# A change to a kernel

A Trainium2 kernel in raw Bass. Each change is traced through the code before it is run; then its result is given, and at the end why.

## The inputs

From the reference program:

~~~python
kernel_name = 'mk_xattn_ffn_d2_seqx_r4_1a9d7b'
~~~

The reference program's inputs, by name, type and shape:

~~~text
x: float32 [4, 512, 512]
ctx_1024: float32 [4, 512, 256]
L0_xattn_in_proj_w: float32 [512, 256]
L0_xattn_conv_w: float32 [512, 4]
L0_xattn_conv_b: float32 [512]
L0_xattn_x_proj_w: float32 [48, 512]
L0_xattn_dt_proj_w: float32 [512, 16]
L0_xattn_dt_proj_b: float32 [512]
L0_xattn_A_log: float32 [512, 16]
L0_xattn_D: float32 [512]
L0_ffn_gate_weight: float32 [64, 512]
L0_ffn_gate_up_proj: float32 [64, 384, 512]
L0_ffn_down_proj: float32 [64, 512, 192]
L0_ffn_similarity: float32 [64, 64]
L1_xattn_Wq: float32 [512, 2048]
L1_xattn_Wk: float32 [256, 2048]
L1_xattn_Wv: float32 [256, 2048]
L1_xattn_Wo: float32 [2048, 512]
L1_xattn_gq: float32 [128]
L1_xattn_gk: float32 [128]
L1_ffn_w1: float32 [2048, 512]
L1_ffn_w2: float32 [512, 2048]
~~~

## The kernel

This version passes the check below. Parts that the changes do not touch are left out, as marked.

~~~python
import concourse.bass as bass
from concourse import mybir
from contextlib import ExitStack
FP32 = mybir.dt.float32
F32R = mybir.dt.float32r
BF16 = mybir.dt.bfloat16
I32 = mybir.dt.int32
U32 = mybir.dt.uint32
ALU = mybir.AluOpType
ACT = mybir.ActivationFunctionType
AX = mybir.AxisListType
P = 128
BATCH, SEQ, DM = 4, 512, 512
ST = SEQ // P
NT = BATCH * ST
EPS = 1e-5
# ... lines 17 to 20 left out
DS = 16
DR = 16
TAPS = 4
G = 2
NG = DS // G
NE, TOPK, SELK, THRESH = 64, 8, 4, 0.5
FI = 192
KD = DM // P
WS = 4
MAXT = BATCH * SEQ * TOPK // P + NE
MINT = BATCH * SEQ * TOPK // P
FILLS, FILL, FILL_Y = BATCH * NG // 2 - 1, 14, 5
T_END, T_PAIRS = P, P + NE
EB = (NE - 1).bit_length()
NH, HD = 16, 128
KVS = BATCH * (SEQ // P) * (NH * HD // DM)
DF = 2048
KF = DF // P
FN = DM * DF // P
MAGIC = 1.5 * 2.0 ** 23
# ... lines 41 to 45 left out
def wait(eng, sem, value):
    if not isinstance(value, int) or value > 0:
        eng.wait_ge(sem, value)
def words(x):
    return x.bitcast(FP32)
# ... lines 51 to 61 left out
class Pipe:
    def __init__(self, nc, ctx):
        self.nc, self.ctx = nc, ctx
    def sb(self, name, shape, dt=FP32):
        return self.ctx.enter_context(self.nc.sbuf_tensor(name, shape, dt))
    def ps(self, name, shape, dt=FP32):
        return self.ctx.enter_context(self.nc.psum_tensor(name, shape, dt))
    def sem(self, name):
        return self.nc.alloc_semaphore(name)
def make_constants(nc, c):
    const_made = c.const_made
    with nc.Block() as block:
        @block.gpsimd
        def _(pool):
            pool.memset(c.ident[:, :], 0.0).then_inc(const_made, 1)
            pool.memset(c.power[:, :], -0.5)
# ... lines 78 to 84 stand in the diff
        bn6, bn2 = p.sb(f"{tag}_bn6", [P, NT, 6]), p.sb(f"{tag}_bn2", [P, NT, 2])
        vare = p.sb(f"{tag}_vare", [P, NT])
        stats_made, aggregated = p.sem(f"{tag}_stats_made"), p.sem(f"{tag}_aggregated")
        eps_added, rooted = p.sem(f"{tag}_eps_added"), p.sem(f"{tag}_rooted")
        @block.sync
        def _(sp):
            for out, in_, sem in loads:
# ... lines 92 to 114 stand in the diff
        p = Pipe(nc, ctx)
        block = ctx.enter_context(nc.Block())
# ... lines 117 to 128 left out
        pos = p.sb("pos", [P, EC, SEQ])
# ... lines 130 to 134 left out
        x_loaded = p.sem("x_loaded")
# ... lines 136 to 293 left out
        block = ctx.enter_context(nc.Block())
# ... lines 295 to 353 left out
        def _(pool):
            with pool.Fori(0, BATCH) as b:
                with pool.Fori(0, NG // 2) as n2:
                    for par in range(2):
                        pool_waits(pool, c, bc_loaded[par], (b * (NG // 2) + n2) * 32 + 32)
                        for ec in range(EC):
                            q = (b * NG + n2 * 2 + par) * EC + ec
                            pool_waits(pool, c, scanned, q + 1)
                            pool_waits(pool, c, product_made, q + 1)
                            pool.tensor_tensor(out=b_u[:, ec % 2, :, :],
                                               in0=m.du[:, ds1(b * EC + ec), :].broadcast_to([P, G, SEQ]),
                                               in1=bc[:, par, 0, :, :], op=ALU.mult).then_inc(input_made, 1)
# ... lines 366 to 442 left out
        block = ctx.enter_context(nc.Block())
        w_gate = p.sb("w_gate", [P, KD, NE])
        xn_t = p.sb("xn_t", [P, 2, KD, P])
        ps_xt = [p.ps(f"ps_xt{i}", [P, KD * P]) for i in range(2)]
        ps_l = [p.ps(f"ps_l{i}", [P, NE]) for i in range(2)]
        gate_loaded, normed = p.sem("gate_loaded"), p.sem("normed")
# ... lines 449 to 456 left out
        def _(pool):
            for i, (src, out, here) in enumerate(pieces):
                pool_waits(pool, c, kv_high, i + 1)
                pool.tensor_tensor(out=out[1], in0=src, in1=out[0], op=ALU.subtract)
        @block.sync
        def _(sp):
            sp.dma_start(w_gate[:, :, :], d["gate_w"].rearrange("(k p) e -> p k e", p=P)).then_inc(gate_loaded, 16)
            sp.dma_start(m.sim[:, :], d["similarity"]).then_inc(m.sim_loaded, 16)
        @block.vector
        def _(dve):
            with dve.Fori(0, NT) as t:
                row = lambda x: x[:, ds1(t), :].rearrange("p a l -> p (a l)")
                dve.tensor_scalar(out=row(m.xn), in0=row(c.X), scalar1=c.rstd[:, ds1(t)],
                                  scalar2=c.nbias[:, ds1(t)], op0=ALU.mult, op1=ALU.add).then_inc(normed, 1)
# ... lines 471 to 510 left out
        block = ctx.enter_context(nc.Block())
# ... lines 512 to 514 left out
        ones = p.sb("ones", [P, P], BF16)
        before = p.sb("before", [P, P], BF16)
# ... lines 517 to 531 left out
        cnt_i, tiles = p.sb("cnt_i", [P, NE], I32), p.sb("tiles", [P, NE])
# ... lines 533 to 555 left out
        def _(sp):
            for s in range(KVS):
                b, t, hg = kv_step(s)
                sp.wait_ge(v_kept, s + 1)
                sp.dma_start(m.v_dram[b, t, hg, :, :], v_out[s % VB][:, :]).then_inc(v_stored[s % VB], 16)
            for i in range(VB):
                sp.wait_ge(v_stored[i], 16 * len(range(i, KVS, VB)))
# ... lines 563 to 581 left out
        def _(act):
            act.wait_ge(shifted, 1)
            act.activation(m.logits[:, :, :], m.logits[:, :, :], ACT.Exp).then_inc(exp_done, 1)
            for s in range(KVS):
                act.wait_ge(v_made, s + 1)
                if s >= VB:
                    act.wait_ge(v_stored[s % VB], 16 * (s // VB))
                act.activation(v_out[s % VB][:, :], ps_v[s % VB][:, :], ACT.Copy).then_inc(v_kept, 1)
# ... lines 590 to 592 left out
            def link(ins):
                n[0] += 1
                ins.then_inc(dve_step, 1)
                dve.wait_ge(dve_step, n[0])
# ... lines 597 to 734 left out
def dispatch(nc, c, m, d):
    with ExitStack() as ctx:
        p = Pipe(nc, ctx)
        block = ctx.enter_context(nc.Block())
        N = NH * HD
        KB, TB = 6, 2
        raw = [p.sb(f"kv_raw{i}", [P, N]) for i in range(2)]
# ... lines 742 to 755 left out
        half, slope = p.sb("kv_half", [P, NH], I32), p.sb("kv_slope", [P, NH])
        @block.sync
        def _(sp):
            for j in range(KC):
                sp.dma_start(raw[j][:, :], d["w_k"][j * P:(j + 1) * P, :]).then_inc(raw_loaded[j], 16)
            with nc.allow_non_contiguous_dma(reason="one value a partition"):
                sp.dma_start(g_q[:, :], d["g_q"].rearrange("(p a) -> p a", a=1)).then_inc(gains, 16)
                sp.dma_start(g_k[:, :], d["g_k"].rearrange("(p a) -> p a", a=1)).then_inc(gains, 16)
            for s in range(KVS):
                b, t, hg = kv_step(s)
                sp.wait_ge(k_kept, s + 1)
                sp.dma_start(m.k_dram[b, t, hg, :, :], k_out[:, s % ST, :]).then_inc(k_stored[s % ST], 16)
            for i in range(ST):
                sp.wait_ge(k_stored[i], 16 * KVS // ST)
        @block.gpsimd
        def _(pool):
            for t in range(NT):
                for k in range(TOPK):
                    pool.indirect_dma_start(m.rows_dram, bass.IndirectOffsetOnAxis(ap=m.pos[:, k, t:t + 1], axis=0),
                                            m.xn[:, t, :], None).then_inc(sent, 16)
            pool.wait_ge(sent, 16 * NT * TOPK)
# ... lines 777 to 817 left out
            def link(ins):
                n[0] += 1
                ins.then_inc(rooted, 1)
                dve.wait_ge(rooted, n[0])
            def root(t):
                x, y = ssum[:, t % 2, :], rs[:, t % 2, :]
                link(dve.tensor_scalar(out=x, in0=x, scalar1=HD * EPS, scalar2=None, op0=ALU.add))
                link(dve.tensor_scalar(out=half[:, :], in0=x.bitcast(I32), scalar1=1, scalar2=None,
                                       op0=ALU.logical_shift_right))
                link(dve.tensor_scalar(out=y.bitcast(I32), in0=half[:, :], scalar1=-1.0, scalar2=float(0x5f3759df),
                                       op0=ALU.mult, op1=ALU.add))
                for _ in range(3):
                    link(dve.scalar_tensor_tensor(out=slope[:, :], in0=y, scalar=-0.5, in1=y, op0=ALU.mult,
                                                  op1=ALU.mult))
                    link(dve.tensor_tensor(out=slope[:, :], in0=slope[:, :], in1=x, op=ALU.mult))
                    link(dve.scalar_tensor_tensor(out=y, in0=slope[:, :], scalar=1.5, in1=y, op0=ALU.add,
                                                  op1=ALU.mult))
            def normalize(s):
                t, j = s // ST, s % ST
                wait(dve, k_turned, s - ST + 1)
                dve.tensor_tensor(out=by_head(k_n[:, j, :]), in0=by_head(ps_k[s % KB][:, :]),
                                  in1=rs[:, t % 2, j * ST:(j + 1) * ST].rearrange("p (h n) -> p h n", n=1)
                                  .broadcast_to([P, ST, HD]), op=ALU.mult).then_inc(k_normed, 1)
# ... lines 841 to 856 left out
def experts(nc, c, m, d):
    with ExitStack() as ctx:
        p = Pipe(nc, ctx)
        block = ctx.enter_context(nc.Block())
# ... lines 861 to 873 left out
        ps_o = [p.ps(f"ps_o{i}", [P, DM]) for i in range(2)]
# ... lines 875 to 878 left out
        y_stored = [p.sem("y_stored0"), p.sem("y_stored1")]
        ended = p.sem("ended")
# ... lines 881 to 886 stand in the diff
        silu_made = p.sem("silu_made")
        hid_made = p.sem("hid_made")
# ... lines 889 to 895 left out
        def _(pool):
            def load_raw(e, slot):
                pool.dma_start(raw_gu[slot][:, :], d["gate_up"][ds1(e), :, :].rearrange("a p f -> (a p) f"))\
                    .then_inc(raw_loaded[slot], 16)
            def load_down(e, slot):
                pool.dma_start(w_dn[:, slot, :, :].rearrange("p k f -> p (k f)"),
                               d["down"][ds1(e), :, :].rearrange("a p f -> (a p) f")).then_inc(dn_loaded[slot], 16)
# ... lines 903 to 994 left out
        def _(pe):
# ... lines 996 to 1016 left out
            def turn_hidden(i, par):
                pe.wait_ge(hid_made, i + 3)
                pe.wait_ge(hid_t_made, i + 1)
                for k in range(2):
                    tr = pe.transpose(ps_h[par][:, k * P:(k + 1) * P],
# ... lines 1022 to 1032 left out
            np = pairs(pe)
# ... lines 1034 to 1048 left out
        def _(act):
            act.sem_inc(rows_high, 2)
            def keep_rows(i, par):
                act.wait_ge(rows_turned, i + 1)
                act.wait_ge(gu_made, i + 1)
                act.activation(rows_t[par][0][:, :, :].rearrange("p k l -> p (k l)"), ps_x[par][:, :],
                               ACT.Copy).then_inc(rows_high, 1)
            def silu(i, par):
# ... lines 1057 to 1071 stand in the diff
                dve.sem_inc(s, 2)
            def low_rows(i, par):
                dve.wait_ge(rows_high, i + 3)
                flat = lambda x: x[:, :, :].rearrange("p k l -> p (k l)")
                dve.tensor_tensor(out=flat(rows_t[par][1]), in0=ps_x[par][:, :], in1=flat(rows_t[par][0]),
                                  op=ALU.subtract).then_inc(rows_low, 1)
# ... lines 1078 to 1091 left out
            np = pairs(dve)
            low_rows(0, 0)
# ... lines 1094 to 1237 stand in the diff
        block = ctx.enter_context(nc.Block())
        HG = 4
        U = 2 * HG
        NPP = BATCH * NH // U
        NU = BATCH * NH
        w_q = p.sb("w_q", [P, 2, 2, KD, HD], F32R)
        w_o = p.sb("w_o", [P, 2, HG, 2, DM], F32R)
        x_t = p.sb("x_t", [P, 2, 2, KD, SEQ], F32R)
# ... lines 1246 to 1250 left out
        o_t = halves("o_t", [P, 2, HG, SEQ])
        prob = p.sb("prob", [P, ST, SEQ])
        q_sq = p.sb("q_sq", [P, SEQ])
        q_ms, q_rs = p.sb("q_ms", [P, ST]), p.sb("q_rs", [P, 2, ST])
        ones = p.sb("a_ones", [P, 1])
        RING, PER = 4, TOPK * ST
        got = p.sb("got_row", [P, RING, DM])
        xn = p.sb("a_xn_row", [P, DM])
        bn6, bn2, vare = p.sb("a_bn6", [P, 6]), p.sb("a_bn2", [P, 2]), p.sb("a_vare", [P, 1])
        arrived = [p.sem(f"a_arrived{i}") for i in range(RING)]
# ... lines 1261 to 1272 stand in the diff
        q_made, q_high, q_low = p.sem("q_made"), p.sem("q_high"), p.sem("q_low")
        qsum_made, q_mean, q_rooted = p.sem("qsum_made"), p.sem("q_mean"), p.sem("q_rooted")
# ... lines 1275 to 1286 left out
        def arriving(u, i):
# ... lines 1288 to 1290 left out
            return b * PER + n, (b + 1) * ST + n // TOPK, n % TOPK
        def token_tile(u, lag):
            b, k = u // NH, u % NH - lag
# ... lines 1294 to 1308 stand in the diff
                             m.wq_dram[u % NH, :, :, :, :].rearrange("p a k l -> p (a k l)"))\
                    .then_inc(wq_loaded[u % 2], 16)
# ... lines 1311 to 1319 left out
            def load_o(g):
                wait(sp, y_made, ST * (g - 1))
                sp.dma_start(words(w_o[:, g % 2, :, :, :]),
# ... lines 1323 to 1329 stand in the diff
            for u in range(NU):
                if u + 2 < NU:
                    load_q(u + 2)
                    load_kv(u + 2)
                if u % HG == 0:
                    load_o(u // HG)
        @block.tensor
        def _(pe):
# ... lines 1338 to 1345 left out
            def both(x, f):
                return f(x[0]), f(x[1])
            def moving(b, half, i):
                return x_t[:, ds1(b & 1), half, i, :].rearrange("p a l -> p (a l)")
# ... lines 1350 to 1356 stand in the diff
                                     for i in range(KD)]).then_inc(q_made, 1)
            def q_sums(pp, k):
# ... lines 1359 to 1364 left out
            def scores(pp, k, qt):
# ... lines 1366 to 1371 left out
                product(ps_s[qt % 2][:, :], [(both(q_t, lambda x: x[:, par, qt * P:(qt + 1) * P]),
                                              both(k_t, lambda x: x[:, par, :]))]).then_inc(s_made, 1)
            def turn(pp, k, qt):
# ... lines 1375 to 1377 left out
                for kt in range(ST):
                    tr = pe.transpose(ps_p[qt % 2][:, kt * P:(kt + 1) * P], prob[:, qt, kt * P:(kt + 1) * P],
# ... lines 1380 to 1389 left out
            def output(pp, grp, t):
                g = pp * 2 + grp
                if t == 0:
                    pe.wait_ge(wo_loaded[grp], 16 * (pp + 1))
                    pe.wait_ge(o_low, HG * g + HG)
# ... lines 1395 to 1400 left out
            def turn_token(pp, k):
                u = pp * U + k
                tok = token_tile(u, 2)
                if tok:
                    pe.wait_ge(t_normed, tok[0] + 1)
                    wait(pe, y_added, u - HG)
                    wait(pe, t_low, tok[0])
                    for i in range(KD):
                        tr = pe.transpose(ps_y[:, i * P:(i + 1) * P], xn[:, i * P:(i + 1) * P], c.ident[:, :])
                    tr.then_inc(t_turned, 1)
                    tokens_turned[0] = tok[0] + 1
# ... lines 1412 to 1417 stand in the diff
            def unit(pe, pp, k):
                nxt = (pp, k + 1) if k + 1 < U else (pp + 1, 0)
# ... lines 1420 to 1442 left out
        def x_part(t, half):
            return x_t[:, t // ST % 2, half, :, t % ST * P:(t % ST + 1) * P]
        @block.scalar
        def _(act):
            def copy(out, in_, sem, **kw):
                act.activation(out, in_, ACT.Copy, **kw).then_inc(sem, 1)
# ... lines 1449 to 1464 left out
            def exponent(pp, k, qt):
# ... lines 1466 to 1468 left out
                act.activation(prob[:, qt, :], ps_s[qt % 2][:, :], ACT.Exp, scale=q_rs[:, k % 2, qt:qt + 1],
                               bias=neg[:, qt:qt + 1], accum_out=den[:, qt:qt + 1]).then_inc(exp_done, 1)
            def turned(pp, k, qt):
# ... lines 1472 to 1484 left out
            def token_part(pp, k):
                tok = token_tile(pp * U + k, 2)
                if tok:
                    act.wait_ge(t_turned, tok[0] + 1)
                    b = tok[1] // ST
                    wait(act, q_made, NH * (b - 1))
                    copy(x_part(tok[1], 0), ps_y[:, :].rearrange("p (k l) -> p k l", k=KD), t_high)
# ... lines 1492 to 1497 stand in the diff
                if more:
                    k_part(*nxt)
# ... lines 1500 to 1515 left out
        def _(pool):
            def waits(sem, value):
                pool_waits(pool, c, sem, value)
# ... lines 1519 to 1528 left out
            def q_root(pp, k):
                u = pp * U + k
                waits(q_mean, u + 1)
                pool.tensor_tensor(out=q_rs[:, k % 2, :], in0=q_ms[:, :], in1=c.power[:, 0:ST], op=ALU.pow)\
                    .then_inc(q_rooted, 1)
            def normalize(pp, k, qt):
                u = pp * U + k
                waits(rden_made, u * 2 + qt // 2 + 1)
                pool.tensor_scalar(out=prob[:, qt, :], in0=prob[:, qt, :], scalar1=rden[:, qt:qt + 1], scalar2=1.0,
                                   op0=ALU.mult, op1=ALU.mult).then_inc(p_normed, 1)
            def gather(pp, k, i):
                piece = arriving(pp * U + k, i)
                if piece:
                    g, t, kk = piece
                    wait(pool, added, g - RING + 1)
                    pool.indirect_dma_start(got[:, g % RING, :], None, m.y_dram,
                                            bass.IndirectOffsetOnAxis(ap=m.pos[:, kk, t:t + 1], axis=0))\
                        .then_inc(arrived[g % RING], 16)
            def token_root(pp, k):
                tok = token_tile(pp * U + k, 1)
                if tok:
                    waits(t_eps, tok[0] + 1)
# ... lines 1551 to 1556 stand in the diff
                q_root(0, 0)
            def unit(pool, pp, k):
# ... lines 1559 to 1575 left out
        def _(dve):
            def low(out, ps, hi, waits_for, count, sem):
                dve.wait_ge(waits_for, count)
                dve.tensor_tensor(out=out, in0=ps, in1=hi, op=ALU.subtract).then_inc(sem, 1)
# ... lines 1580 to 1630 left out
            def token_stats(pp, k):
                tok = token_tile(pp * U + k, 0)
                if tok:
                    n, t = tok
                    dve.wait_ge(added, (n + 1) * TOPK)
                    dve.bn_stats(bn6[:, :], c.X[:, t, :]).then_inc(t_stats, 1)
                    dve.wait_ge(t_stats, n + 1)
                    dve.bn_aggr(bn2[:, :], bn6[:, :]).then_inc(t_aggregated, 1)
# ... lines 1639 to 1642 left out
            def token_norm(pp, k):
                tok = token_tile(pp * U + k, 1)
                if tok:
                    n, t = tok
                    dve.wait_ge(t_rooted, n + 1)
                    dve.scalar_tensor_tensor(out=c.nbias[:, t:t + 1], in0=bn2[:, 0:1], scalar=-1.0,
                                             in1=c.rstd[:, t:t + 1], op0=ALU.mult, op1=ALU.mult).then_inc(t_biased, 1)
                    dve.wait_ge(t_biased, n + 1)
                    wait(dve, t_turned, n)
                    dve.tensor_scalar(out=xn[:, :], in0=c.X[:, t, :], scalar1=c.rstd[:, t:t + 1],
                                      scalar2=c.nbias[:, t:t + 1], op0=ALU.mult, op1=ALU.add).then_inc(t_normed, 1)
            def token_part(pp, k):
                tok = token_tile(pp * U + k, 2)
                if tok:
# ... lines 1657 to 1662 stand in the diff
                nxt, more = ((pp, k + 1) if k + 1 < U else (pp + 1, 0)), not is_last(pp, k)
                maxima(pp, k, 0)
# ... lines 1665 to 1692 left out
def feed_forward(nc, c, m):
    with ExitStack() as ctx:
        p = Pipe(nc, ctx)
        block = ctx.enter_context(nc.Block())
        ident = p.sb("ident_b", [P, P], BF16)
# ... lines 1698 to 1700 left out
        hf = [p.sb(f"hf{i}", [P, DF]) for i in range(2)]
        hq = [p.sb(f"hq{i}", [P, DF], BF16) for i in range(2)]
# ... lines 1703 to 1709 left out
        step = p.sem("ff_step")
        xq_made, xq_turned, xq_kept = p.sem("xq_made"), p.sem("xq_turned"), p.sem("xq_kept")
        h_made, gelu_made = p.sem("h_made"), p.sem("gelu_made")
        hq_made, hq_turned, hq_kept = p.sem("hq_made"), p.sem("hq_turned"), p.sem("hq_kept")
# ... lines 1714 to 1763 left out
        def _(act):
            def ahead(t, par):
# ... lines 1766 to 1769 left out
                wait(act, hq_made, t - 1)
                wait(act, hq_half_made, t - 1)
                for n in range(4):
                    act.wait_ge(h_made, t * 4 + n + 1)
                    act.activation(hf[par][:, n * SEQ:(n + 1) * SEQ], ps_h[n][:, :], ACT.Gelu,
                                   scale=stat[:, par, 2:3]).then_inc(gelu_made, 1)
            def behind(t, par):
                wait(act, y_made, t)
                for i in range(2):
                    act.wait_ge(hq_turned, t * 2 + i + 1)
                    act.activation(hq_t[:, i * 8:(i + 1) * 8, :].rearrange("p k l -> p (k l)"), ps_t[i][:, :],
                                   ACT.Copy).then_inc(hq_kept, 1)
            def shift(t, par):
                act.wait_ge(h_scaled, t + 1)
                act.activation(hf[par][:, :], hf[par][:, :], ACT.Copy, scale=stat[:, par, 4:5], bias=MAGIC)\
# ... lines 1785 to 1787 left out
        def _(pool):
            def part(t, par):
# ... lines 1790 to 1797 stand in the diff
            def link(t, n, ins):
                ins.then_inc(step, 1)
                dve.wait_ge(step, n + 1)
            def scales(t, n, x, s, w_step):
                link(t, n, dve.tensor_reduce(s[:, 0:1], x, AX.X, ALU.max, apply_absolute_value=True))
                link(t, n + 1, dve.tensor_scalar(out=s[:, 0:1], in0=s[:, 0:1], scalar1=EPS, scalar2=1.0 / QMAX,
                                                 op0=ALU.max, op1=ALU.mult))
                link(t, n + 2, dve.reciprocal(s[:, 1:2], s[:, 0:1]))
                link(t, n + 3, dve.tensor_scalar(out=s[:, 2:3], in0=s[:, 0:1], scalar1=w_step, scalar2=None,
                                                 op0=ALU.mult))
# ... lines 1808 to 1850 left out
def program(nc, d, out, stages=STAGES):
    with ExitStack() as ctx:
        p = Pipe(nc, ctx)
        c = Holder()
        c.X = p.sb("X", [P, NT, DM])
        c.ident = p.sb("ident", [P, P])
        c.power = p.sb("power", [P, P])
        c.rstd = p.sb("rstd", [P, NT])
        c.nbias = p.sb("nbias", [P, NT])
        c.w_step = p.sb("w_step", [P, 2])
        c.ternary_dram = [nc.dram_tensor(f"ternary{i}_dram", [P, FN], BF16, kind="Internal").ap() for i in range(2)]
# ... lines 1862 to 1864 left out
        with nc.cleanup_on_exit(), ExitStack() as ssm:
# ... lines 1866 to 1875 left out
            m.y_dram = nc.dram_tensor("y_dram", [(MINT + FILLS * FILL_Y) * P, DM], FP32, kind="Internal").ap()
            assert min(m.rows_dram.shape[0], m.y_dram.shape[0]) >= (MAXT + 2) * P
            m.bc_dram = nc.dram_tensor("bc_dram", [BATCH, 2 * DS, SEQ], FP32, kind="Internal").ap()
            ssm_inputs(nc, c, m, d)
            norm_statistics(nc, c, "n0")
# ... lines 1881 to 1887 stand in the diff
            m.wo_dram = scratch("wo_dram", [NH, P, 2, DM])
            moe = ctx.enter_context(ExitStack())
            q = Pipe(nc, moe)
            m.pos = q.sb("pos_row", [P, TOPK, NT], U32)
            m.weight = q.sb("weight", [P, NT, TOPK])
            m.table = q.sb("table", [1, T_PAIRS + 1], I32)
            with nc.cleanup_on_exit():
                with ExitStack() as first:
                    q = Pipe(nc, first)
                    m.xn = q.sb("xn", [P, NT, DM])
# ... lines 1898 to 1902 left out
                    with ExitStack() as raws:
# ... lines 1904 to 1907 left out
                        norm_statistics(nc, c, "n1", [
                            (m.raw_wv[:, :, :], d["w_v"].rearrange("(k p) n -> p k n", p=P), m.wv_here),
                            (m.raw_ctx[:, :, :].rearrange("p b (k l) -> p (b k) l", k=KC),
                             d["ctx_t"].rearrange("(b k p) l -> p (b k) l", p=P, k=KC), m.ctx_here)])
                        router_logits(nc, c, m, d)
# ... lines 1913 to 1923 stand in the diff
            m.w1q = p.sb("w1q", [P, KD, DF], BF16)
            m.w2q = p.sb("w2q", [P, KF, DM], BF16)
            m.w_here = [nc.alloc_semaphore("w1_here"), nc.alloc_semaphore("w2_here")]
            loads = [(w[:, :, :].rearrange("p k n -> p (k n)"), c.ternary_dram[i], m.w_here[i])
                     for i, w in enumerate((m.w1q, m.w2q))]
            norm_statistics(nc, c, "n3", loads)
            feed_forward(nc, c, m)
        store_output(nc, c, out)
def store_output(nc, c, out):
    stored = nc.alloc_semaphore("stored")
    with nc.Block() as block:
        @block.sync
        def _(sp):
            sp.dma_start(out.rearrange("(t p) n -> p t n", p=P), c.X[:, :, :]).then_inc(stored, 16)
            sp.wait_ge(stored, 16)
# ... lines 1939 to 1973 left out
~~~

## The check

Each version is built for the chip and then run in the instruction-level simulator with its race detector on. The run must end, and the outputs must be finite and agree with the reference within bounds. A version can fail by a data race, a semaphore race, a deadlock, NaN or inf, wrong values, a read of memory that it has not written, or a refusal by the build. The simulator fills memory that was never written with NaN and refuses most reads of bytes that still belong to an earlier tile.

## Change 1, to the kernel above

~~~diff
--- before.py
+++ after.py
@@ -78,7 +78,7 @@
             pool.wait_ge(const_made, 1)
             pool.affine_select(out=c.ident[:, :], in_=c.ident[:, :], compare_op=ALU.not_equal, fill=1.0,
                                base=0, pattern=[[-1, P]], channel_multiplier=1).then_inc(const_made, 1)
-def norm_statistics(nc, c, tag, loads=(), tiles=NT):
+def norm_statistics(nc, c, tag, loads=()):
     with ExitStack() as ctx:
         p = Pipe(nc, ctx)
         block = ctx.enter_context(nc.Block())
@@ -92,23 +92,23 @@
                 sp.dma_start(out, in_).then_inc(sem, 16)
         @block.vector
         def _(dve):
-            with dve.Fori(0, tiles) as t:
+            with dve.Fori(0, NT) as t:
                 dve.bn_stats(bn6[:, ds1(t), :].rearrange("p a b -> p (a b)"),
                              c.X[:, ds1(t), :].rearrange("p a b -> p (a b)")).then_inc(stats_made, 1)
-            dve.wait_ge(stats_made, tiles)
-            for t in range(tiles):
+            dve.wait_ge(stats_made, NT)
+            for t in range(NT):
                 aggr = dve.bn_aggr(bn2[:, t, :], bn6[:, t, :])
             aggr.then_inc(aggregated, 1)
             dve.wait_ge(aggregated, 1)
-            dve.tensor_scalar(out=vare[:, 0:tiles], in0=bn2[:, 0:tiles, 1], scalar1=EPS, scalar2=None,
+            dve.tensor_scalar(out=vare[:, 0:NT], in0=bn2[:, 0:NT, 1], scalar1=EPS, scalar2=None,
                               op0=ALU.add).then_inc(eps_added, 1)
             dve.wait_ge(rooted, 1)
-            dve.scalar_tensor_tensor(out=c.nbias[:, 0:tiles], in0=bn2[:, 0:tiles, 0], scalar=-1.0, in1=c.rstd[:, 0:tiles],
+            dve.scalar_tensor_tensor(out=c.nbias[:, 0:NT], in0=bn2[:, 0:NT, 0], scalar=-1.0, in1=c.rstd[:, 0:NT],
                                      op0=ALU.mult, op1=ALU.mult)
         @block.gpsimd
         def _(pool):
             pool.wait_ge(eps_added, 1)
-            pool.tensor_tensor(out=c.rstd[:, 0:tiles], in0=vare[:, 0:tiles], in1=c.power[:, 0:tiles],
+            pool.tensor_tensor(out=c.rstd[:, 0:NT], in0=vare[:, 0:NT], in1=c.power[:, 0:NT],
                                op=ALU.pow).then_inc(rooted, 1)
 def ssm_inputs(nc, c, m, d):
     with ExitStack() as ctx:
@@ -881,6 +881,24 @@
         raw_w = p.sb("raw_aw", [P, 2, DM])
         out_w = p.sb("out_aw", [P, 2, 2, DM], F32R)
         aw_loaded, aw_high, aw_low, aw_stored = (p.sem(x) for x in ("aw_loaded", "aw_high", "aw_low", "aw_stored"))
+        CH, RS, AHEAD = 1024, 4, NE // 2 - 1
+        NC = FN // CH
+        raw_ff, tern = p.sb("raw_ff", [P, RS, CH]), p.sb("tern", [P, 2, CH], BF16)
+        part, sums, totals = p.sb("ff_part", [P, 2 * NC]), p.sb("ff_sums", [P, 2]), p.sb("ff_totals", [P, 2])
+        every, scale = p.sb("ff_every", [P, 2 * P]), p.sb("ff_scale", [P, 2])
+        ff_loaded = [p.sem(f"ff_loaded{i}") for i in range(RS)]
+        abs_made, sums_made, sums_stored, every_loaded = (p.sem(x) for x in ("abs_made", "sums_made", "sums_stored",
+                                                                             "every_loaded"))
+        scale_step, scale_made = p.sem("scale_step"), p.sem("scale_made")
+        ff_scaled, ff_clipped, tern_made, tern_stored = (p.sem(x) for x in ("ff_scaled", "ff_clipped", "tern_made",
+                                                                            "tern_stored"))
+        def ff_chunk(n):
+            i, k = n // NC % 2, n % NC
+            if i == 0:
+                per = DF // CH
+                return (d["w1"][k // per * P:(k // per + 1) * P, k % per * CH:(k % per + 1) * CH], None)
+            per = CH // DM
+            return (d["w2"][k * per * P:(k + 1) * per * P, :].rearrange("(k p) n -> p k n", p=P), per)
         rows_turned = p.sem("rows_turned")
         rows_high, rows_low = p.sem("rows_high"), p.sem("rows_low")
         gu_made = p.sem("gu_made")
@@ -1057,15 +1075,66 @@
                 act.wait_ge(gu_made, i + 3)
                 act.wait_ge(hid_made, i + 1)
                 act.activation(silu_g[par][:, :], ps_gu[par][:, 0:FI], ACT.Silu).then_inc(silu_made, 1)
+            def load_ff(n):
+                if n >= 2 * NC + RS:
+                    act.wait_ge(tern_made, n - 2 * NC - RS + 1)
+                elif n >= RS:
+                    act.wait_ge(abs_made, n - RS + 1)
+                src, parts = ff_chunk(n)
+                to = raw_ff[:, n % RS, :]
+                act.dma_start(to.rearrange("p (k n) -> p k n", k=parts) if parts else to, src)\
+                    .then_inc(ff_loaded[n % RS], 16)
+            def absolute(n):
+                act.wait_ge(ff_loaded[n % RS], n // RS * 16 + 16)
+                act.activation(tern[:, n % 2, :], raw_ff[:, n % RS, :], ACT.Abs, accum_out=part[:, n:n + 1])\
+                    .then_inc(abs_made, 1)
+            def scaled(q):
+                n = 2 * NC + q
+                act.wait_ge(scale_made, 1)
+                act.wait_ge(ff_loaded[n % RS], n // RS * 16 + 16)
+                act.activation(raw_ff[:, n % RS, :], raw_ff[:, n % RS, :], ACT.Copy, scale=scale[:, q // NC:q // NC + 1],
+                               bias=MAGIC).then_inc(ff_scaled, 1)
+            def store_ff(q):
+                act.wait_ge(tern_made, q + 1)
+                act.dma_start(c.ternary_dram[q // NC][:, q % NC * CH:(q % NC + 1) * CH], tern[:, q % 2, :])\
+                    .then_inc(tern_stored, 16)
+            def ternary(j, par):
+                a, q = 2 * (j - 2) + par, j - AHEAD + 2 * NC
+                if j < 2:
+                    load_ff(2 * j + par)
+                elif a - 2 >= 0 and a - 2 < 2 * NC:
+                    load_ff(a - 2 + RS)
+                if 0 <= a < 2 * NC:
+                    absolute(a)
+                if j == NC + 4 and par == 0:
+                    act.wait_ge(sums_made, 1)
+                    act.dma_start(m.sums_dram.rearrange("a (p i) -> (a p) i", p=P), sums[:, :]).then_inc(sums_stored, 16)
+                if j == NC + 5 and par == 0:
+                    act.wait_ge(sums_stored, 16)
+                    act.dma_start(every[:, :], m.sums_dram.broadcast_to([P, 2 * P])).then_inc(every_loaded, 16)
+                if q >= 0 and par == 0:
+                    scaled(q)
+                if q >= 1 and par == 1:
+                    store_ff(q - 1)
+                    if q - 1 + RS < 2 * NC:
+                        load_ff(2 * NC + q - 1 + RS)
             np = pairs(act)
             keep_rows(0, 0)
             silu(0, 0)
             keep_rows(1, 1)
-            with act.Fori(0, np) as j:
+            def both(j, also):
                 for par in range(2):
                     i = j * 2 + par
                     silu(i + 1, 1 - par)
                     keep_rows(i + 2, par)
+                    if also:
+                        ternary(j, par)
+            for j in range(AHEAD):
+                both(j, True)
+            store_ff(2 * NC - 1)
+            with act.Fori(AHEAD, np) as j:
+                both(j, False)
+            act.wait_ge(tern_stored, 2 * NC * 16)
         @block.vector
         def _(dve):
             for s in (hid_made, hid_t_made, y_made, rows_low):
@@ -1094,144 +1163,49 @@
             hidden(0, 0)
             low_rows(1, 1)
             keep_hidden(0, 0)
-            with dve.Fori(0, np) as j:
+            steps = [0]
+            def link(ins):
+                steps[0] += 1
+                ins.then_inc(scale_step, 1)
+                dve.wait_ge(scale_step, steps[0])
+            def ternary(j, par):
+                q = j - AHEAD + 2 * NC
+                if j == NC + 3 and par == 0:
+                    dve.wait_ge(abs_made, 2 * NC)
+                    dve.tensor_reduce(sums[:, :], part[:, :].rearrange("p (i n) -> p i n", i=2), AX.X, ALU.add)\
+                        .then_inc(sums_made, 1)
+                if j == NC + 6 and par == 0:
+                    dve.wait_ge(every_loaded, 16)
+                    link(dve.tensor_reduce(totals[:, :], every[:, :].rearrange("p (q i) -> p i q", i=2), AX.X, ALU.add))
+                    link(dve.tensor_scalar(out=totals[:, :], in0=totals[:, :], scalar1=1.0 / (P * FN), scalar2=EPS,
+                                           op0=ALU.mult, op1=ALU.max))
+                    link(dve.reciprocal(scale[:, :], totals[:, :]))
+                    dve.sem_inc(scale_made, 1)
+                    link(dve.reciprocal(c.w_step[:, :], scale[:, :]))
+                if q >= 0:
+                    x = raw_ff[:, q % RS, :]
+                    if par == 0:
+                        dve.wait_ge(ff_scaled, q + 1)
+                        dve.tensor_scalar(out=x, in0=x, scalar1=MAGIC - 1.0, scalar2=MAGIC + 1.0, op0=ALU.max,
+                                          op1=ALU.min).then_inc(ff_clipped, 1)
+                    else:
+                        dve.wait_ge(ff_clipped, q + 1)
+                        wait(dve, tern_stored, 16 * (q - 1))
+                        dve.tensor_scalar(out=tern[:, q % 2, :], in0=x, scalar1=-MAGIC, scalar2=None, op0=ALU.add)\
+                            .then_inc(tern_made, 1)
+            def both(j, also):
                 for par in range(2):
                     i = j * 2 + par
                     hidden(i + 1, 1 - par)
                     low_rows(i + 2, par)
                     keep_out(i, j, par)
                     keep_hidden(i + 1, 1 - par)
-def combine(nc, c, m, d):
-    with ExitStack() as ctx:
-        p = Pipe(nc, ctx)
-        block = ctx.enter_context(nc.Block())
-        got = p.sb("got", [P, 2 * TOPK, DM])
-        arrived = [p.sem(f"arrived{i}") for i in range(2 * TOPK)]
-        added = p.sem("added")
-        raw = [p.sb(f"raw{i}", [P, FN]) for i in range(2)]
-        ternary = [p.sb(f"ternary{i}", [P, FN], BF16) for i in range(2)]
-        part, sums = p.sb("part", [P, 2]), p.sb("sums", [P, 2])
-        ones = p.sb("ones_f", [P, P])
-        scale = p.sb("w_scale", [P, 2])
-        ps_sum = p.ps("ps_sum", [P, 2])
-        loaded = [p.sem("raw_loaded0"), p.sem("raw_loaded1")]
-        ternary_made, stored = p.sem("ternary_made"), p.sem("ternary_stored")
-        ones_made, step, totals = p.sem("ones_made"), p.sem("wq_step"), p.sem("totals")
-        part_made = [p.sem("part_made0"), p.sem("part_made1")]
-        @block.sync
-        def _(sp):
-            sp.dma_start(raw[0][:, :].rearrange("p (k n) -> p k n", k=KD),
-                         d["w1"].rearrange("(k p) n -> p k n", p=P)).then_inc(loaded[0], 16)
-            sp.dma_start(raw[1][:, :].rearrange("p (k n) -> p k n", k=KF),
-                         d["w2"].rearrange("(k p) n -> p k n", p=P)).then_inc(loaded[1], 16)
-            for i in range(2):
-                sp.wait_ge(ternary_made, i + 1)
-                sp.dma_start(c.ternary_dram[i], ternary[i][:, :]).then_inc(stored, 16)
-            sp.wait_ge(stored, 32)
-        @block.scalar
-        def _(act):
-            for i in range(2):
-                act.wait_ge(loaded[i], 16)
-                act.activation(ternary[i][:, :], raw[i][:, :], ACT.Abs, accum_out=part[:, i:i + 1])\
-                    .then_inc(part_made[i], 1)
-        @block.tensor
-        def _(pe):
-            pe.wait_ge(ones_made, 1)
-            pe.wait_ge(part_made[0], 1)
-            pe.wait_ge(part_made[1], 1)
-            pe.matmul(ps_sum[:, :], ones[:, :], part[:, :], start=True, stop=True).then_inc(totals, 1)
-        @block.gpsimd
-        def _(pool):
-            pool.memset(ones[:, :], 1.0).then_inc(ones_made, 1)
-            for t in range(ST):
-                for k in range(TOPK):
-                    n, slot = t * TOPK + k, (t % 2) * TOPK + k
-                    if t >= 2:
-                        pool.wait_ge(added, n - 2 * TOPK + 1)
-                    pool.indirect_dma_start(got[:, slot, :], None, m.y_dram,
-                                            bass.IndirectOffsetOnAxis(ap=m.pos[:, k, t:t + 1], axis=0))\
-                        .then_inc(arrived[slot], 16)
-        @block.vector
-        def _(dve):
-            n_steps = [0]
-            def link(ins):
-                n_steps[0] += 1
-                ins.then_inc(step, 1)
-                dve.wait_ge(step, n_steps[0])
-            def scales():
-                dve.wait_ge(totals, 1)
-                link(dve.tensor_scalar(out=sums[:, :], in0=ps_sum[:, :], scalar1=1.0 / (P * FN), scalar2=EPS,
-                                       op0=ALU.mult, op1=ALU.max))
-                link(dve.reciprocal(scale[:, :], sums[:, :]))
-                link(dve.reciprocal(c.w_step[:, :], scale[:, :]))
-            def quantize(i, stage):
-                if stage == 0:
-                    link(dve.tensor_scalar(out=raw[i][:, :], in0=raw[i][:, :], scalar1=scale[:, i:i + 1], scalar2=1.0,
-                                           op0=ALU.mult, op1=ALU.min))
-                if stage == 1:
-                    link(dve.tensor_scalar(out=raw[i][:, :], in0=raw[i][:, :], scalar1=-1.0, scalar2=MAGIC,
-                                           op0=ALU.max, op1=ALU.add))
-                if stage == 2:
-                    dve.tensor_scalar(out=ternary[i][:, :], in0=raw[i][:, :], scalar1=-MAGIC, scalar2=None,
-                                      op0=ALU.add).then_inc(ternary_made, 1)
-            for t in range(ST):
-                for k in range(TOPK):
-                    n, slot = t * TOPK + k, (t % 2) * TOPK + k
-                    dve.wait_ge(arrived[slot], 16 * (t // 2 + 1))
-                    if k:
-                        dve.wait_ge(added, n)
-                    dve.scalar_tensor_tensor(out=c.X[:, t, :], in0=got[:, slot, :],
-                                             scalar=m.weight[:, t, k:k + 1], in1=c.X[:, t, :],
-                                             op0=ALU.mult, op1=ALU.add).then_inc(added, 1)
-            scales()
-            for i in range(2):
-                for stage in range(3):
-                    quantize(i, stage)
-def turn_tokens(nc, c, m, d):
-    with ExitStack() as ctx:
-        p = Pipe(nc, ctx)
-        block = ctx.enter_context(nc.Block())
-        xn = p.sb("a_xn", [P, ST, DM])
-        xn_t = p.sb("a_xn_t", [P, 2, KD, SEQ], F32R)
-        ps_xt = [p.ps(f"ps_at{i}", [P, KD * P]) for i in range(2)]
-        normed, turned = p.sem("a_normed"), p.sem("a_turned")
-        kept, kept_low = p.sem("a_kept"), p.sem("a_kept_low")
-        stored = p.sem("a_stored")
-        @block.sync
-        def _(sp):
-            sp.wait_ge(kept_low, ST)
-            sp.dma_start(m.x_dram[:, :], words(xn_t[:, :, :, :].rearrange("p a k l -> p (a k l)"))).then_inc(stored, 16)
-            sp.wait_ge(stored, 16)
-        @block.tensor
-        def _(pe):
-            for t in range(ST):
-                pe.wait_ge(normed, t + 1)
-                wait(pe, kept_low, t - 1)
-                for k in range(KD):
-                    tr = pe.transpose(ps_xt[t % 2][:, k * P:(k + 1) * P], xn[:, t, k * P:(k + 1) * P],
-                                      c.ident[:, :])
-                tr.then_inc(turned, 1)
-        def part(t, half):
-            return xn_t[:, half, :, t * P:(t + 1) * P]
-        @block.scalar
-        def _(act):
-            for t in range(ST):
-                act.wait_ge(turned, t + 1)
-                act.activation(part(t, 0), ps_xt[t % 2][:, :].rearrange("p (k l) -> p k l", k=KD), ACT.Copy)\
-                    .then_inc(kept, 1)
-        @block.vector
-        def _(dve):
-            def normalize(t):
-                dve.tensor_scalar(out=xn[:, t, :], in0=c.X[:, t, :], scalar1=c.rstd[:, t:t + 1],
-                                  scalar2=c.nbias[:, t:t + 1], op0=ALU.mult, op1=ALU.add).then_inc(normed, 1)
-            normalize(0)
-            normalize(1)
-            for t in range(ST):
-                if t + 2 < ST:
-                    normalize(t + 2)
-                dve.wait_ge(kept, t + 1)
-                dve.tensor_tensor(out=part(t, 1), in0=ps_xt[t % 2][:, :].rearrange("p (k l) -> p k l", k=KD),
-                                  in1=part(t, 0), op=ALU.subtract).then_inc(kept_low, 1)
+                    if also:
+                        ternary(j, par)
+            for j in range(AHEAD):
+                both(j, True)
+            with dve.Fori(AHEAD, np) as j:
+                both(j, False)
 def attention(nc, c, m, d):
     with ExitStack() as ctx:
         p = Pipe(nc, ctx)
@@ -1261,12 +1235,16 @@
         added, t_stats, t_aggregated, t_eps = (p.sem(x) for x in ("a_added", "t_stats", "t_aggregated", "t_eps"))
         t_rooted, t_biased, t_normed = p.sem("t_rooted"), p.sem("t_biased"), p.sem("t_normed")
         t_turned, t_high, t_low = p.sem("t_turned"), p.sem("t_high"), p.sem("t_low")
+        f_bn6, f_bn2, f_vare = p.sb("f_bn6", [P, ST, 6]), p.sb("f_bn2", [P, ST, 2]), p.sb("f_vare", [P, ST])
+        f_arrived = [p.sem(f"f_arrived{i}") for i in range(2 * TOPK)]
+        f_added, f_stats, f_aggregated, f_eps = (p.sem(x) for x in ("f_added", "f_stats", "f_aggregated", "f_eps"))
+        f_rooted, f_biased, f_normed = p.sem("f_rooted"), p.sem("f_biased"), p.sem("f_normed")
+        f_turned, f_high, f_low = p.sem("f_turned"), p.sem("f_high"), p.sem("f_low")
         high, neg, den, rden = (p.sb(x, [P, ST]) for x in ("high", "neg", "a_den", "rden"))
         ps_s = [p.ps(f"ps_s{i}", [P, SEQ]) for i in range(2)]
         ps_p = [p.ps(f"ps_p{i}", [P, SEQ]) for i in range(2)]
         ps_q, ps_b = p.ps("ps_q", [P, SEQ]), p.ps("ps_b", [P, ST])
         ps_o, ps_y = p.ps("ps_o", [P, SEQ]), p.ps("ps_yo", [P, DM])
-        x_loaded = p.sem("xt_loaded")
         wq_loaded, wo_loaded = [p.sem("wq_loaded0"), p.sem("wq_loaded1")], [p.sem("wo_loaded0"), p.sem("wo_loaded1")]
         kv_loaded = [p.sem("kv_loaded0"), p.sem("kv_loaded1")]
         k_high, k_low, v_high, v_low = (p.sem(x) for x in ("k_high", "k_low", "v_high", "v_low"))
@@ -1294,15 +1272,15 @@
             if b + 1 >= BATCH or k not in STATS:
                 return None
             return b * ST + STATS.index(k), (b + 1) * ST + STATS.index(k)
+        def first_slot(t, k):
+            return words(o_t[t % 2][:, k // HG, k % HG, :])
+        first_banks = [ps_s[0], ps_s[1], ps_p[0], ps_p[1]]
         def is_last(pp, k):
             return isinstance(pp, int) and pp * U + k == NU - 1
         def is_first(pp, k):
             return isinstance(pp, int) and pp * U + k == 0
         @block.sync
         def _(sp):
-            def load_x():
-                sp.dma_start(words(x_t[:, 0, :, :, :].rearrange("p a k l -> p (a k l)")), m.x_dram[:, :])\
-                    .then_inc(x_loaded, 16)
             def load_q(u):
                 wait(sp, q_made, u - 1)
                 sp.dma_start(words(w_q[:, u % 2, :, :, :].rearrange("p a k l -> p (a k l)")),
@@ -1323,7 +1301,6 @@
                              m.wo_dram[g % HG * HG:(g % HG + 1) * HG, :, :, :].rearrange("h p a n -> p h a n"))\
                     .then_inc(wo_loaded[g % 2], 16)
             load_q(0)
-            load_x()
             load_kv(0)
             load_q(1)
             load_kv(1)
@@ -1350,7 +1327,7 @@
             def q_product(pp, k):
                 u, b, par = pp * U + k, pp // 2, k % 2
                 pe.wait_ge(wq_loaded[par], 16 * (pp * (U // 2) + k // 2 + 1))
-                pe.wait_ge(x_loaded, 16)
+                pe.wait_ge(f_low, ST)
                 wait(pe, t_low, ST * b)
                 wait(pe, q_low, u)
                 product(ps_q[:, :], [((w_q[:, par, 0, i, :], w_q[:, par, 1, i, :]), (moving(b, 0, i), moving(b, 1, i)))
@@ -1412,6 +1389,12 @@
             def before(pp, k):
                 return (pp, k - 1) if k else (pp - 1, U - 1)
             def prologue(pe):
+                for t in range(ST):
+                    pe.wait_ge(f_normed, t + 1)
+                    for i in range(KD):
+                        tr = pe.transpose(first_banks[t][:, i * P:(i + 1) * P], prob[:, t, i * P:(i + 1) * P],
+                                          c.ident[:, :])
+                    tr.then_inc(f_turned, 1)
                 pe.wait_ge(consts, 1)
                 q_product(0, 0)
                 q_sums(0, 0)
@@ -1492,6 +1475,9 @@
             def prologue(act):
                 k_part(0, 0)
                 v_part(0, 0)
+                for t in range(ST):
+                    act.wait_ge(f_turned, t + 1)
+                    copy(x_part(t, 0), first_banks[t][:, :].rearrange("p (k l) -> p k l", k=KD), f_high)
                 q_part(0, 0)
             def unit(act, pp, k):
                 nxt, more = ((pp, k + 1) if k + 1 < U else (pp + 1, 0)), not is_last(pp, k)
@@ -1551,6 +1537,20 @@
                     pool.tensor_tensor(out=c.rstd[:, tok[1]:tok[1] + 1], in0=vare[:, :], in1=c.power[:, 0:1],
                                        op=ALU.pow).then_inc(t_rooted, 1)
             def prologue(pool):
+                def root(t):
+                    waits(f_eps, t + 1)
+                    pool.tensor_tensor(out=c.rstd[:, t:t + 1], in0=f_vare[:, t:t + 1], in1=c.power[:, 0:1],
+                                       op=ALU.pow).then_inc(f_rooted, 1)
+                for t in range(ST):
+                    for k in range(TOPK):
+                        if t >= 2:
+                            pool.wait_ge(f_added, (t - 2) * TOPK + k + 1)
+                        pool.indirect_dma_start(first_slot(t, k), None, m.y_dram,
+                                                bass.IndirectOffsetOnAxis(ap=m.pos[:, k, t:t + 1], axis=0))\
+                            .then_inc(f_arrived[t % 2 * TOPK + k], 16)
+                    if t:
+                        root(t - 1)
+                root(ST - 1)
                 pool.memset(ones[:, :], 1.0).then_inc(consts, 1)
                 k_part(0, 0)
                 v_part(0, 0)
@@ -1657,6 +1657,40 @@
                     n, t = tok
                     low(x_part(t, 1), ps_y[:, :].rearrange("p (k l) -> p k l", k=KD), x_part(t, 0), t_high, n + 1, t_low)
             def prologue(dve):
+                def combine(t):
+                    for k in range(TOPK):
+                        n = t * TOPK + k
+                        dve.wait_ge(f_arrived[t % 2 * TOPK + k], 16 * (t // 2 + 1))
+                        if k:
+                            dve.wait_ge(f_added, n)
+                        dve.scalar_tensor_tensor(out=c.X[:, t, :], in0=first_slot(t, k), scalar=m.weight[:, t, k:k + 1],
+                                                 in1=c.X[:, t, :], op0=ALU.mult, op1=ALU.add).then_inc(f_added, 1)
+                    dve.wait_ge(f_added, (t + 1) * TOPK)
+                    dve.bn_stats(f_bn6[:, t, :], c.X[:, t, :]).then_inc(f_stats, 1)
+                    dve.wait_ge(f_stats, t + 1)
+                    dve.bn_aggr(f_bn2[:, t, :], f_bn6[:, t, :]).then_inc(f_aggregated, 1)
+                    dve.wait_ge(f_aggregated, t + 1)
+                    dve.tensor_scalar(out=f_vare[:, t:t + 1], in0=f_bn2[:, t, 1:2], scalar1=EPS, scalar2=None,
+                                      op0=ALU.add).then_inc(f_eps, 1)
+                def norm(t):
+                    dve.wait_ge(f_rooted, t + 1)
+                    dve.scalar_tensor_tensor(out=c.nbias[:, t:t + 1], in0=f_bn2[:, t, 0:1], scalar=-1.0,
+                                             in1=c.rstd[:, t:t + 1], op0=ALU.mult, op1=ALU.mult).then_inc(f_biased, 1)
+                    dve.wait_ge(f_biased, t + 1)
+                    dve.tensor_scalar(out=prob[:, t, :], in0=c.X[:, t, :], scalar1=c.rstd[:, t:t + 1],
+                                      scalar2=c.nbias[:, t:t + 1], op0=ALU.mult, op1=ALU.add).then_inc(f_normed, 1)
+                def low_part(t):
+                    low(x_part(t, 1), first_banks[t][:, :].rearrange("p (k l) -> p k l", k=KD), x_part(t, 0),
+                        f_high, t + 1, f_low)
+                for t in range(ST):
+                    combine(t)
+                    if t >= 1:
+                        norm(t - 1)
+                    if t >= 2:
+                        low_part(t - 2)
+                norm(ST - 1)
+                low_part(ST - 2)
+                low_part(ST - 1)
                 q_part(0, 0)
                 q_mean_part(0, 0)
             def unit(dve, pp, k):
@@ -1790,8 +1824,8 @@
                 pool_waits(pool, c, h_clipped, t + 1)
                 if not isinstance(t, int) or t >= 2:
                     pool_waits(pool, c, hq_turned, (t - 1) * 2)
-                pool.tensor_scalar(out=hq[par][:, 0:DF // 2], in0=hf[par][:, 0:DF // 2], scalar1=-MAGIC, scalar2=None,
-                                   op0=ALU.add).then_inc(hq_made, 1)
+                pool.tensor_scalar(out=hq[par][:, 0:DF // 2], in0=hf[par][:, 0:DF // 2], scalar1=-MAGIC, scalar2=1.0,
+                                   op0=ALU.add, op1=ALU.mult).then_inc(hq_made, 1)
             schedule(pool, (1, part))
         @block.vector
         def _(dve):
@@ -1881,7 +1915,7 @@
             ssm_scan(nc, c, m)
         if stages >= 2:
             scratch = lambda name, shape, dt=FP32: nc.dram_tensor(name, shape, dt, kind="Internal").ap()
-            m.x_dram = scratch("x_dram", [P, 2 * KD * SEQ])
+            m.sums_dram = scratch("sums_dram", [1, 2 * P])
             m.k_dram = scratch("k_dram", [BATCH, ST, ST, P, DM])
             m.v_dram = scratch("v_dram", [BATCH, ST, ST, P, DM])
             m.wq_dram = scratch("wq_dram", [NH, P, 2, KD, HD])
@@ -1913,11 +1947,8 @@
                     route(nc, c, m)
                     dispatch(nc, c, m, d)
                 experts(nc, c, m, d)
-                combine(nc, c, m, d)
         if stages >= 3:
             with nc.cleanup_on_exit():
-                norm_statistics(nc, c, "n2", tiles=ST)
-                turn_tokens(nc, c, m, d)
                 attention(nc, c, m, d)
             moe.close()
         if stages >= 4:
~~~

### Trace

1. Hunks in order.
 - `norm_statistics`: `tiles` becomes `NT`.
 - `experts` allocations: `raw_ff`, `tern`, `part`, `sums`, `totals`, `every`, `scale`, 14 semaphores, `ff_chunk`.
 - `experts` act: `load_ff`, `absolute`, `scaled`, `store_ff`, 31 unrolled pairs, then `Fori(AHEAD, np)`, last wait 256.
 - `experts` vector: `link`, `ternary`, the same split. `combine` and `turn_tokens` go.
 - `attention`: `f_*` buffers and semaphores; `load_x` and `x_loaded` go; prologues of pe, act, pool and dve make the first four token tiles in `o_t`, `prob`, `ps_s`, `ps_p`, `x_t`.
 - `feed_forward`: Pool gets `scalar2=1.0, op1=ALU.mult`.
 - `program`: `x_dram` becomes `sums_dram` [1, 256]; three calls go.

2. `norm_statistics`: every remaining printed call used the default NT = 16, so the bounds are unchanged. Closed.

3. Chunk geometry. FN = 8192, CH = 1024, NC = 8, AHEAD = 31. For w1, chunk k is rows of block k//2 and columns (k%2)*1024; the offset in a [P, (k n)] row is (k//2)*2048 + (k%2)*1024 = k*1024. For w2, chunk k holds row blocks 2k and 2k+1 of 512 columns, offset k*1024. `store_ff` writes at `q % NC * CH` of `ternary_dram[q // NC]`. The layout agrees with the old one.

4. Loads. j = 0, 1 give n = 0..3. From j = 3, `load_ff(a - 2 + RS)` with a = 2..17 gives n = 4..19. From q = 1..12, n = 19+q gives 20..31. Each comes once. For n = 4 the wait is `abs_made` 1, and `absolute(0)` precedes it. For n = 19 it is 16, met at j = 9. For n = 20 it is `tern_made` 1, so the last reader of slot 0 is done. `ff_loaded[n % RS]` has one load in flight per slot, since n+4 is issued only after n was consumed. Closed by those waits.

5. Does `absolute(a)` overwrite `tern[:, a % 2, :]` unordered with a-2? The preceding `load_ff(a+2)` waits `abs_made` a-1, so a-2 is complete. DVE's first `tern` write follows its `abs_made` 16 wait. Closed.

6. Scale chain. DVE at j = 11 reduces `part` as (i n), eight chunks per matrix; act stores at j = 12 after `sums_made`, reloads at j = 13 after `sums_stored` 16; DVE at j = 14 waits `every_loaded` and reduces over q, keeping i. Each dependent step is linked, and `scale_made` is raised after the reciprocal's link. Act's `scaled(0)` is at j = 15. Every wait points to an earlier step, so no cycle. Rounding before the clip to MAGIC±1, both exact in fp32, gives the same -1, 0, 1.

7. Ternary passes, q = j-15. DVE par 0 waits `ff_scaled` q+1; act issued `scaled(q)` in the same half-step, after `silu` and `keep_rows`, which DVE's `low_rows` already needs. DVE par 1 waits `ff_clipped` q+1. Act par 1 stores q-1 after `tern_made` q, which DVE reached at j-1. No cycle. At the end `store_ff(15)` needs `tern_made` 16, raised at j = 30. Tiles are at least MINT = 128, so 64 pairs exceed 31.

8. Can `wait(dve, tern_stored, 16 * (q - 1))` be met by the wrong store? It protects slot q%2, read by store q-2. Take q = 3: the wait is 32, meant for stores 0 and 1. Store 2 is issued by act at j = 18, par 1, after `tern_made` 3 only. DVE raised 3 at q = 2 after `tern_stored` 16, which may be store 0 alone. So stores 1 and 2 can both be in flight while DVE waits for 32. Nothing in `store_ff` waits for an earlier store:
 `act.wait_ge(tern_made, q + 1)` then `.then_inc(tern_stored, 16)`.
 The intervening `load_ff(2 * NC + q - 1 + RS)` waits `tern_made` as well, and `scaled` waits loads.

9. Does act's queue order the two stores? The Trainium skill's DMA page says completion is not FIFO per issuing engine, and that two DMAs in flight on one semaphore can fill each other's count; it asks for one semaphore per in-flight slot. Thus 16 from store 0 plus increments of 2 can reach 32 with store 1 unfinished, and DVE then overwrites `tern[:, 1, :]` while store 1 reads it. The printed kernel elsewhere splits by slot: `v_stored[s % VB]`, `k_stored[s % ST]`, `arrived[g % RING]`. The lines using `aw_stored` are left out. The pattern recurs for q = 2..15: at q = 2 the threshold is 16 with stores 0 and 1 possibly open. The final wait of 256 is safe.

10. Attention gathers. `first_slot(t, k)` is one of eight 512-word rows of `o_t[t % 2]`. For t = 2, k = 0, Pool waits `f_added` 1, the reader of that slot at t = 0. `f_arrived[...]` has one gather per slot in flight; DVE waits 16, then 32. Closed.

11. Prologue progress. Pool: gathers 0, gathers 1, root 0, gathers 2 (`f_added` 1..8), root 1, gathers 3, root 2, root 3. DVE: combine 0, combine 1, norm 0, combine 2, norm 1, low 0, combine 3, norm 2, low 1, norm 3, low 2, low 3. `f_eps` and `f_rooted` interlock forward. Act must pass `k_part(0, 0)` and `v_part(0, 0)`; their bodies are left out. `consts` comes after root 3, and pe needs it only after the transposes.

12. Banks and reuse. Tile t has its own bank; act copies after `f_turned` t+1, DVE subtracts after `f_high` t+1, so the two never meet in one bank. `pe.wait_ge(f_low, ST)` precedes the scores, hence covers `ps_s`, `ps_p` and `x_t`. It also puts later `o_t` writes after all `f_added`. `prob` is rewritten after `s_made`, behind the transposes on pe.

13. First reads: `c.X`, `m.pos`, `m.weight` and `y_dram` are those `combine` used; `f_bn6`, `f_bn2`, `f_vare`, `prob` are written before being read, with waits between. The Pool multiply by 1.0 keeps the value. The space total of `experts` (about 21 KiB more) cannot be formed from the printed lines.

14. The arithmetic, layout and progress hold. The one fault is `tern_stored`: a shared DMA semaphore with intermediate waits while two stores may be open. The wait itself is ambiguous before any overwrite occurs, so a semaphore race is met first, with the data race behind it. A pass would require the detector to take stores from one queue as completing in order.

Verdict before the run: it fails with a semaphore race (chance of passing: 36 in 100).

### Result

The version failed with a semaphore race.

~~~text
SemaphoreRace: DVE (I-7498) waits for semaphore $185 tern_stored >= 16, which can be met by Activation (I-6758) (incremented it to 16) and also by Activation (I-6777) (incremented it to 32): on hardware the wait may pass after either.
~~~

## Trying a fix

Steps 8 and 9 found this fault. The message names its first instance: at q = 2 DVE waits for `tern_stored` >= 16, and Activation's stores 0 and 1 take the shared count to 16 and 32. Each `tern` slot needs its own semaphore.

~~~diff
--- before.py
+++ after.py
@@ -891,6 +891,6 @@
                                                                              "every_loaded"))
         scale_step, scale_made = p.sem("scale_step"), p.sem("scale_made")
-        ff_scaled, ff_clipped, tern_made, tern_stored = (p.sem(x) for x in ("ff_scaled", "ff_clipped", "tern_made",
-                                                                            "tern_stored"))
+        ff_scaled, ff_clipped, tern_made = (p.sem(x) for x in ("ff_scaled", "ff_clipped", "tern_made"))
+        tern_stored = [p.sem(f"tern_stored{i}") for i in range(2)]
         def ff_chunk(n):
             i, k = n // NC % 2, n % NC
@@ -1098,5 +1098,5 @@
                 act.wait_ge(tern_made, q + 1)
                 act.dma_start(c.ternary_dram[q // NC][:, q % NC * CH:(q % NC + 1) * CH], tern[:, q % 2, :])\
-                    .then_inc(tern_stored, 16)
+                    .then_inc(tern_stored[q % 2], 16)
             def ternary(j, par):
                 a, q = 2 * (j - 2) + par, j - AHEAD + 2 * NC
@@ -1135,5 +1135,6 @@
             with act.Fori(AHEAD, np) as j:
                 both(j, False)
-            act.wait_ge(tern_stored, 2 * NC * 16)
+            for i in range(2):
+                act.wait_ge(tern_stored[i], NC * 16)
         @block.vector
         def _(dve):
@@ -1191,5 +1192,5 @@
                     else:
                         dve.wait_ge(ff_clipped, q + 1)
-                        wait(dve, tern_stored, 16 * (q - 1))
+                        wait(dve, tern_stored[q % 2], 16 * (q // 2))
                         dve.tensor_scalar(out=tern[:, q % 2, :], in0=x, scalar1=-MAGIC, scalar2=None, op0=ALU.add)\
                             .then_inc(tern_made, 1)
~~~

Before pass q, its slot has had q // 2 stores, so 16 * (q // 2) counts exactly those. Store q on the same semaphore follows `tern_made` q + 1, hence follows that wait. Each final wait is 128 for eight stores. One more semaphore is used. The main risk is a second fault further on, in the attention prologue or left-out lines, that the first run never reached. Chance of passing: 77 in 100.

The patched version passed the check.

The run confirms that the split semaphores pass the check, which reports no second fault; the patched version was not run on a chip. The patch cures the fault. It adds no order beyond what each slot's reuse needs, keeps two stores open together and keeps the whole change, at the price of one more semaphore. A semaphore for each slot is not the only cure, as the try has it: one semaphore would also serve if each store were issued only after the store before it had completed, but then two stores could not be open together.

## Why change 1 failed

The deciding rule is in the Trainium skill's DMA page: two DMAs in flight on one semaphore can fill each other's count, so it asks for one semaphore per in-flight slot.

Before the change, `combine` gave each matrix its own `ternary[i]`, stored it once and never reused it. Its only wait on the shared semaphore was for the full 32.

On a chip, eight engines finished with both stores give 16 while eight others have not read store 0's rows. DVE then overwrites them, so a chip could store wrong ternary weights; not run.

The trace in hindsight. The forecast of a semaphore race was right. Steps 8 and 9 decided it, and both hold: step 8 worked q = 3, and step 9 also gave the reported case, "at q = 2 the threshold is 16 with stores 0 and 1 possibly open". The result settles step 14's doubt: the checker does not take one queue's stores as completing in order. The data race behind it is the same fault, and the patched version lacks it. The `k_part` and `v_part` bodies in step 11 and the space total in step 13 rested on left-out lines; the patched version leaves them unchanged and passes, so neither fails the check.

To carry over. When DMAs share one semaphore, check at each intermediate wait for every DMA that the wait does not count: it is safe if it is ordered after the wait, or after the completions that the wait counts. If it is ordered after neither, the count does not name the DMAs that have finished; a semaphore per slot does, provided the slot's next DMA is ordered in one of those two ways.
